# Relational graph layer: normalised rows, typed edge sums, projections and residual

A Trainium2 kernel in Tile, and a series of changes to it. Each change is traced through the code, then its result is given.

The kernel normalises node rows with ReLU, sums source rows by destination and edge type, multiplies the sums by `w` and the node's own row by `wl`, and adds bias and residual. Edges are cut into units of two tiles of 128 slots. Each tile's source rows come by `gather`, or row by row through `begin_fetch`, into `msg`, and TensorE multiplies them by one-hots into one of four PSUM banks. `add_sums` adds a unit's bank into the ring `acc`, which has room for six groups of 128 nodes; finished groups are projected from a queue of `product` calls, and `finish` stores them from `rows` tiles. Tile's tracking, added dependences and the semaphores `counters` and `landings` order the engines, and `general_path` recomputes the output when the edge count does not match.

## The inputs

The reference program's inputs, by name, type and shape:

~~~text
x: float32 [12500, 256]
src: int32 [212500]
dst: int32 [212500]
edge_type_8: int32 [212500]
L0_gnn_weight: float32 [8, 256, 256]
L0_gnn_h_bias: float32 [256]
L0_gnn_loop_weight: float32 [256, 256]
~~~

## The kernel

This version passes the check below. Parts that the changes do not touch are left out, as marked.

~~~python
import dataclasses
from contextlib import ExitStack
import concourse.bass as bass
import concourse.tile as tile
from concourse import mybir
from concourse.masks import make_identity, make_lower_triangular
from concourse._compat import with_exitstack
F32 = mybir.dt.float32
BF16 = mybir.dt.bfloat16
U8 = mybir.dt.uint8
I32 = mybir.dt.int32
AF = mybir.ActivationFunctionType
ALU = mybir.AluOpType
AX = mybir.AxisListType
PSUM = bass.MemoryType.PSUM
DRAM = bass.MemoryType.DRAM
SYNC_DEP = mybir.DependencyInfo(mybir.DependencyClass.Sync, mybir.DependencyReason.DATA)
DVE = mybir.EngineType.DVE
SP = mybir.EngineType.SP
ACT = mybir.EngineType.Activation
P = 128
EPS = 1e-5
ALPHA = 0.5
XG = 4
EDGES = 271
TURN = 16
RAW = 80
SPAN = TURN * EDGES
BEFORE = 6
WIDE = 312
SHIFT = 6
LASTS = 22
PLACES = 32
TURNS = 256
NEAR = 8
WIN = 22
TAPER = 2
REACH = ((0, 13), (5, 17))
GROUP = 128
SLOTS = 6
CLEARED = 3
RING = GROUP * SLOTS
MSGS = 66
AHEAD = 64
STARTED = 24
STEEP = 2
NARROW = 170
SLOPE = 5
NEXT = 24
CLOSE = 8
SINGLE = 26
FETCH = 4
SOURCES = 32
BY_SP = (0, 2)
HOLD = 8
FAR = 40
STORE = 44
COUNTERS = 4
LANDINGS = 68
QUAD = 4
LEAD = 4
PAIR = 2
LAG = 1
BANKS = 4
DELAY = 6
REST = 3
SOON = 8
BATCH = 4
SHARED = 3
ROWS = 6
STAGED = 10
FIRST = 4
LATE = -4
PREP = 232
LOADED = 20
EARLY = 30
SETTLE = 4
ROOM = 5
SHARE = 1.15
OVERDUE = 24
REGS = 16
class Plan:
    def __init__(self, N, E):
        U = PAIR * P
        first = RAW * U
        self.NU = NU = -(-E // U) if E <= first else RAW + -(-(E - first) // EDGES)
        self.EU = E - (NU - 1) * U if E <= first else E - first - (NU - RAW - 1) * EDGES
        self.NB = NB = 1 + -(-max(0, NU - RAW) // P)
        self.NT = NU * PAIR - (1 if self.EU <= P else 0)
        self.rate = N / E * EDGES
# ... lines 91 to 113 left out
def general_path(tc, x, src, dst, etype, bias, out, h32, w, wl, ident):
    nc = tc.nc
    N, D = x.shape
    E = src.shape[0]
    KC = D // P
    R = w.shape[2] // D
    with tc.tile_pool(name="gd", bufs=1, space=DRAM) as gd, \
            tc.tile_pool(name="gc", bufs=1) as gc, \
            tc.tile_pool(name="gs", bufs=1) as gs, \
            tc.tile_pool(name="gp", bufs=1, space=PSUM) as gp:
        hx = gd.tile([N * R, D], F32, name="hx")
        acc = gd.tile([N + P, D], F32, name="gacc")
        before = gc.tile([P, P], F32, name="before")
        make_lower_triangular(nc, before, val=1.0, diag=False)
        spare = gc.tile([P, 1], F32, name="spare")
        nc.gpsimd.iota(spare, pattern=[[0, 1]], base=N, channel_multiplier=1,
                       allow_small_or_imprecise_dtypes=True)
        bias_bc = gc.tile([P, D], F32, name="bias_bc")
        nc.sync.dma_start(
            bias_bc, bass.AP(tensor=bias.tensor, offset=bias.offset, ap=[[0, P], [1, D]]))
        def at(a, start, n):
            return a[start : start + n] if isinstance(start, int) else a[bass.ds(start, n)]
        def nodes(d0, n):
            hr = gs.tile([P, D], F32, name="g_hr")
            nc.sync.dma_start(hr[:n], at(h32, d0, n))
            xr = gs.tile([P, D], F32, name="g_xr")
            nc.sync.dma_start(xr[:n], at(x, d0, n))
            pt = gp.tile([P, KC, P], F32, name="g_pt")
            for c in range(KC):
                nc.tensor.transpose(pt[:, c, :n], hr[:n, c * P : (c + 1) * P], ident[:n, :n])
            ht = gs.tile([P, KC, P], F32, name="g_ht")
            nc.vector.tensor_copy(ht[:, :, :n], pt[:, :, :n])
            ph = gp.tile([P, D], F32, name="g_ph")
# ... lines 147 to 151 left out
            hs = gs.tile([P, R, D], F32, name="g_hs")
            for r in range(R):
                pr = gp.tile([P, D], F32, name="g_pr")
# ... lines 155 to 161 left out
        def edges(e0, n):
            column = [[1, n], [1, 1]]
            c = {}
            for name, a in (("s", src), ("d", dst), ("t", etype)):
                i = gs.tile([P, 1], I32, name=f"g_{name}")
                nc.sync.dma_start(i[:n], at(a, e0, n).rearrange("(p q) -> p q", q=1))
                c[name] = gs.tile([P, 1], F32, name=f"g_{name}f")
                nc.vector.tensor_copy(c[name][:n], i[:n])
            row = gs.tile([P, P], I32, name="g_row")
            nc.sync.dma_start(row[:n, :n], at(dst, e0, n).unsqueeze(0).to_broadcast([n, n]))
            same = gs.tile([P, P], F32, name="g_same")
            nc.vector.tensor_copy(same[:n, :n], row[:n, :n])
            nc.vector.tensor_scalar(same[:n, :n], same[:n, :n], c["d"][:n], None, op0=ALU.is_equal)
            earlier = gs.tile([P, P], F32, name="g_earlier")
            nc.vector.tensor_mul(earlier[:n, :n], same[:n, :n], before[:n, :n])
            moved = gs.tile([P, 1], F32, name="g_moved")
            nc.vector.tensor_reduce(moved[:n], earlier[:n, :n], AX.X, ALU.max)
            away = gs.tile([P, 1], F32, name="g_away")
            nc.vector.tensor_sub(away[:n], spare[:n], c["d"][:n])
            nc.vector.tensor_mul(away[:n], away[:n], moved[:n])
            to = gs.tile([P, 1], I32, name="g_to")
            nc.vector.tensor_add(to[:n], away[:n], c["d"][:n])
            of = gs.tile([P, 1], I32, name="g_of")
            nc.vector.scalar_tensor_tensor(
                of[:n], c["s"][:n], float(R), c["t"][:n], op0=ALU.mult, op1=ALU.add)
            m = gs.tile([P, D], F32, name="g_m")
# ... lines 188 to 190 left out
            ps = gp.tile([P, D], F32, name="g_ps")
            nc.tensor.matmul(ps[:n], same[:n, :n], m[:n], start=True, stop=True)
            ss = gs.tile([P, D], F32, name="g_ss")
# ... lines 194 to 216 left out
):
    nc = tc.nc
    N, D = x.shape
    E = src.shape[0]
    R = weight.shape[0]
    KC = D // P
    C = R * WIN
# ... lines 224 to 227 left out
    NT = plan.NT
    U = PAIR * P
    NU = plan.NU
    EU = plan.EU
    NB = plan.NB
    TB, SB = (R - 1).bit_length(), SHIFT
# ... lines 234 to 237 left out
    dram = ctx.enter_context(tc.tile_pool(name="dram", bufs=1, space=DRAM))
    h32 = dram.tile([N, D], F32, name="h32")
    h32_bytes = h32.bitcast(U8).rearrange("n d -> (n d)").unsqueeze(0)
    const = ctx.enter_context(tc.tile_pool(name="const", bufs=1))
    ident = const.tile([P, P], F32, name="ident")
    eps = const.tile([P, 1], F32, name="eps")
    ones = const.tile([P, 1], F32, name="ones")
    w = const.tile([P, KC, R * D], F32, name="w")
    wl = const.tile([P, KC, D], F32, name="wl")
    low = const.tile([P, NB], F32, name="low")
    high = const.tile([P, NB], F32, name="high")
    counts = const.tile([P, NB], F32, name="counts")
    line = const.tile([P, XG * GROUP], F32, name="line")
    ones_b = const.tile([P, P], BF16, name="ones_b")
    zero = const.tile([P, 1], F32, name="zero")
    unused = const.tile([P, D], F32, name="unused")
    steps = const.tile([P, 1], F32, name="steps")
    most = const.tile([P, 1], F32, name="most")
    limit = const.tile([P, 1], F32, name="limit")
    taper = const.tile([P, 2 * PAIR], F32, name="taper")
    flag = const.tile([1, 1], I32, name="flag")
    NK = -(-(N + plan.skew) // RING)
    wraps = const.tile([P, NK], F32, name="wraps")
    def row_of(u):
        return (0, u) if u < RAW else (1 + (u - RAW) // P, (u - RAW) % P)
    NARROWED = max(0, (row_of(NU - 1)[1] + 1 - TAPER) // PAIR * PAIR)
    def reach_of(t):
        b, half, row = place_of(t)
        return REACH[half] if b < NB - 1 or NB > 1 and row < NARROWED else (0, WIN)
    def place_of(t):
        u, i = divmod(t, PAIR)
        half = 0 if PAIR * u + 1 == NT else PAIR - 1 - i
        b, row = row_of(u)
        return b, half, row
    with ExitStack() as main:
        ring = main.enter_context(tc.tile_pool(name="ringp", bufs=1))
        acc = ring.tile([P, KC, R, RING + 2 * WIN], F32, name="acc")
        ep = main.enter_context(tc.tile_pool(name="ep", bufs=1))
        rowp = main.enter_context(tc.tile_pool(name="rowp", bufs=ROWS))
        idx = main.enter_context(tc.tile_pool(name="idx", bufs=2))
        cols = main.enter_context(tc.tile_pool(name="cols", bufs=2))
        small = main.enter_context(tc.tile_pool(name="small", bufs=4))
        msgs = main.enter_context(tc.tile_pool(name="msgs", bufs=MSGS // PAIR))
        ohs = main.enter_context(tc.tile_pool(name="ohs", bufs=2 + LEAD // QUAD))
        early = main.enter_context(tc.tile_pool(name="early", bufs=1))
        marks = main.enter_context(tc.tile_pool(name="marks", bufs=1))
        selves = main.enter_context(tc.tile_pool(name="selves", bufs=SLOTS + 1))
        types = main.enter_context(tc.tile_pool(name="types", bufs=2))
        ps_e = main.enter_context(tc.tile_pool(name="ps_e", bufs=1, space=PSUM))
        banks = [ps_e.tile([P, 512], F32, name=f"ps{i}") for i in range(BANKS)]
        ps_c = main.enter_context(tc.tile_pool(name="ps_c", bufs=1, space=PSUM))
        fixed = ps_c.tile([P, 512], F32, name="fixed")
# ... lines 290 to 292 left out
        ps_d = main.enter_context(tc.tile_pool(name="ps_d", bufs=1, space=PSUM))
        pt = ps_d.tile([P, 512], F32, name="pt")
        ps_o = main.enter_context(tc.tile_pool(name="ps_o", bufs=1, space=PSUM))
        outs = [ps_o.tile([P, 2, D], F32, name=f"po{i}") for i in range(2)]
# ... lines 297 to 300 left out
        counters = [tc.alloc_semaphore(f"rows{i}") for i in range(COUNTERS)]
        fetched, summed = {}, {}
        landings = [tc.alloc_semaphore(f"landed{i}") for i in range(LANDINGS)]
# ... lines 304 to 318 left out
        def load_indices(b):
            nat = {name: ep.tile([P, WIDE + 1], I32, name=f"nat_{name}") for name in "std"}
# ... lines 321 to 330 left out
            nat["spans"] = small.tile([P, 2], I32, name="spans")
# ... lines 332 to 353 left out
        def turned(got, cols, to):
# ... lines 355 to 359 left out
            return [lambda: shared(
                turn, [(2, lambda: nc.vector.tensor_copy(to(), pt[:, :U]))], wait=SETTLE)]
        def work_tile(got, name, tag, dtype=F32):
            got[name] = ep.tile(
                [P, U if tag == 3 else WIDE], dtype, tag=f"work{tag}", name=name)
            return got[name]
        def core(got, name):
            return got[name][:, BEFORE : BEFORE + EDGES]
        def kept_sources(b, got):
            def keep():
                single[b] = idx.tile([P, P], I32, name="single")
                nc.vector.tensor_single_scalar(
                    single[b], got["sf"][:, :P], float(D * 4), op=ALU.mult)
            return [keep]
        def compacted(got, bit, bits, n):
            def step(k):
                m = work_tile(got, "moves", 5, I32)[:, :n]
                nc.vector.tensor_single_scalar(
                    m, packed[:, :n], 1 << (bit + k), op=ALU.bitwise_and)
                nc.vector.copy_predicated(
                    packed[:, : n - (1 << k)], m[:, 1 << k :], packed[:, 1 << k : n])
            return [lambda k=k: step(k) for k in range(bits)]
        def sources(b, got):
            if b == 0:
                def copy():
                    nc.vector.tensor_copy(work_tile(got, "sf", 2)[:, :U], got["s"][:, :U])
                return [copy, *turned(
                    got, "sf", lambda: gidx.setdefault(b, idx.tile([P, U], I32, name="gidx")))]
            def rises():
                nc.vector.tensor_tensor(
                    work_tile(got, "rise", 0), got["d"][:, 1:], got["d"][:, :WIDE], op=ALU.subtract)
            def spans():
                got["from_"] = small.tile([P, 1], F32, name="from_")
                nc.vector.tensor_tensor(got["from_"], got["spans"][:, 0:1], steps, op=ALU.add)
                got["kept"] = small.tile([P, 1], F32, name="kept")
# ... lines 395 to 399 left out
            def stays():
                nc.vector.tensor_scalar(
                    work_tile(got, "stay", 1), got["rise"], 0.0, None, op0=ALU.is_equal)
                firsts[b] = small.tile([P, 1], F32, name="firsts")
                nc.vector.tensor_copy(firsts[b], got["d"][:, BEFORE : BEFORE + 1])
            def shifts():
                nc.vector.scalar_tensor_tensor(
                    work_tile(got, "code", 2), got["d"][:, :WIDE], got["from_"], got["stay"],
                    op0=ALU.subtract, op1=ALU.mult)
            def codes():
                nc.vector.scalar_tensor_tensor(
                    got["code"], got["code"], float(R), got["t"][:, :WIDE], op0=ALU.mult, op1=ALU.add)
            def packs():
                nc.vector.scalar_tensor_tensor(
                    packed, got["s"][:, :WIDE], float(1 << (TB + SB)), got["code"],
                    op0=ALU.mult, op1=ALU.add)
# ... lines 416 to 425 left out
            return [rises, spans, stays, shifts, codes, packs, *compacted(got, TB, SB, WIDE), unpacks,
                    *turned(got, "sf", lambda: gidx.setdefault(b, idx.tile([P, U], I32, name="gidx"))),
                    *kept_sources(b, got)]
        def last_edges(b, got):
            if b == 0:
                return []
            def selves_():
                nc.vector.tensor_tensor(
                    work_tile(got, "same", 5)[:, :EDGES], core(got, "s"), core(got, "d"),
                    op=ALU.is_equal)
            def ends():
                nc.vector.scalar_tensor_tensor(
                    work_tile(got, "end", 2)[:, :EDGES], core(got, "rise"), 1.0, got["same"][:, :EDGES],
                    op0=ALU.is_equal, op1=ALU.mult)
            def moves():
                nc.vector.scalar_tensor_tensor(
                    core(got, "rise"), core(got, "d"), firsts[b], line[:, :EDGES],
                    op0=ALU.subtract, op1=ALU.subtract)
            def codes():
                nc.vector.scalar_tensor_tensor(
                    core(got, "rise"), core(got, "rise"), -2.0 * R, core(got, "t"),
                    op0=ALU.mult, op1=ALU.add)
            def packs():
                nc.vector.scalar_tensor_tensor(
                    packed[:, :EDGES], core(got, "rise"), 1.0, got["end"][:, :EDGES],
                    op0=ALU.add, op1=ALU.mult)
            def number():
                got["ends"] = small.tile([P, 1], F32, name="number")
                nc.vector.tensor_reduce(got["ends"], got["end"][:, :EDGES], AX.X, ALU.add)
                stops[b] = small.tile([P, 1], F32, name="ends")
                nc.vector.tensor_tensor(stops[b], firsts[b], got["ends"], op=ALU.add)
            def kept():
# ... lines 458 to 460 left out
                loops[b] = small.tile([P, 2, PLACES + LASTS], BF16, name="loops")
# ... lines 462 to 465 left out
            def begins():
                at = small.tile([P, LASTS], I32, name="at")
# ... lines 468 to 476 left out
        def columns(b, got):
# ... lines 478 to 480 left out
            def bases():
                if b == 0:
                    got["first"] = got["d"][:, 0:1]
                else:
                    up = small.tile([P, 1], I32, name="up")
                    nc.vector.tensor_single_scalar(
                        up, got["rest"][:, 0:1], TB, op=ALU.logical_shift_right)
                    got["first"] = small.tile([P, 1], F32, name="first")
                    nc.vector.tensor_tensor(got["first"], up, got["from_"], op=ALU.add)
                got["base"] = small.tile([P, 1], F32, name="base")
# ... lines 491 to 520 left out
            def offs():
                off = small.tile([P, 1], F32, name="off")
                nc.vector.tensor_tensor(off, got["from_"], got["base"], op=ALU.subtract)
                got["add"] = small.tile([P, PAIR], F32, name="add")
# ... lines 525 to 529 left out
            def fits():
                fit = got["fit"] = small.tile([P, 1], F32, name="fit")
# ... lines 532 to 534 left out
                far = small.tile([P, 4], F32, name="far")
# ... lines 536 to 546 left out
            def there():
                nc.vector.tensor_scalar(
                    work_tile(got, "there", 1)[:, :U], line[:, :U], got["kept"], None, op0=ALU.is_lt)
# ... lines 550 to 555 left out
            def to():
                for i, (h, _, n) in enumerate(halves):
                    nc.vector.scalar_tensor_tensor(
# ... lines 559 to 561 left out
                        op0=ALU.is_le, op1=ALU.mult)
            def final():
                nc.vector.tensor_tensor(
                    got["col"][:, :U], got["col"][:, :U], got["there"][:, :U], op=ALU.mult)
            def valid():
                nc.vector.tensor_scalar(
                    got["there"][:, :U], got["col"][:, :U], 0.0, None, op0=ALU.is_gt)
            def sum_():
                got["valid"] = small.tile([P, 1], F32, name="valid")
                nc.vector.tensor_reduce(got["valid"], got["there"][:, :U], AX.X, ALU.add)
# ... lines 572 to 576 left out
            if b == 0:
                return [
                    *kept_sources(b, got), bases, plain, plain_from, plain_to, plain_typed, plain_final, plain_sum, *turned(
                        got, "col", lambda: col.setdefault(b, cols.tile([P, U], F32, name="cols")))]
            return [bases, offs, fits, there, moved, to, final, valid, sum_, all_,
                    *turned(got, "col", lambda: col.setdefault(b, cols.tile([P, U], F32, name="cols")))]
        def places(b, got):
            def wraps_():
                got["wrapped"] = small.tile([P, NK], F32, name="wrapped")
                nc.vector.tensor_scalar(
                    got["wrapped"], wraps, got["base"][:, 0:1], None, op0=ALU.is_lt)
            def turns():
                got["turns"] = small.tile([P, 1], F32, name="turns")
                nc.vector.tensor_reduce(got["turns"], got["wrapped"], AX.X, ALU.add)
            def position():
                got["pos"] = small.tile([P, 1], F32, name="pos")
# ... lines 593 to 596 left out
            def turn():
                nc.tensor.transpose(pt[0:1, :P], got["pos"], ident)
            def keep():
                place[b] = small.tile([1, P], I32, name="offs")
                nc.vector.tensor_copy(place[b], pt[0:1, :P])
            return [wraps_, turns, position, lambda: shared(turn, [(2, keep)], wait=SETTLE)]
        def verdict(got):
            def count():
                got["count"] = small.tile([P, 1], F32, name="count")
                nc.vector.tensor_reduce(got["count"], counts, AX.X, ALU.add)
            def total():
                nc.tensor.matmul(pt[0:1, 0:1], got["count"], ones, start=True, stop=True)
            def differs():
                nc.vector.tensor_scalar(flag, pt[0:1, 0:1], float(E), None, op0=ALU.not_equal)
            def compare():
                shared(total, [(2, differs)], wait=SETTLE)
            return [count, compare]
        place = {}
        jobs, active, writes, background = [], [], [], []
        done = {"norm": 0, "weights": False, "late": [], "tile": None, "free": 0, "step": False}
        def shared(first, then, ready=lambda: True, wait=0):
            if done["tile"] is None:
                first()
                for _, f in then:
                    f()
                return
            jobs.append((first, list(then), ready, done["tile"] + wait, done["step"]))
        def advance(t):
            if active:
                at, f, _ = active[0]
                if t is None and writes:
                    writes.pop(0)[2]()
                elif (t is None or at <= t) and not writes:
                    active.pop(0)
                    f()
                    if not active:
                        done["free"] = done["tile"] + ROOM
                return
            for k, (first, then, ready, at, of_step) in enumerate(jobs):
                if ready() and (t is None or max(at, done["free"]) <= t):
                    jobs.pop(k)
                    first()
                    active.extend((done["tile"] + d, f, of_step) for d, f in then)
                    return
        def step():
            while held():
                advance(None)
            done["step"] = True
            background.pop(0)[1]()
            done["step"] = False
        def held():
            return any(j[-1] for j in active) or any(j[-1] for j in jobs)
# ... lines 649 to 659 left out
        def rows_of(a, i):
            d, k, n = pieces[i]
            return a[d : d + k * n].rearrange("(k p) d -> p k d", p=n)
        bunch = []
        def moments(rows_, n, then, begun=None):
            if not bunch:
                bunch.append(small.tile([P, 2 * BATCH, 6], F32, name="stats") if begun is None else begun)
# ... lines 667 to 675 left out
            bunch.append(([], n, then))
        def moments_by_scalar(stats, rows_, first):
            n = len(rows_)
            slots = stats[:, first : first + n, :]
# ... lines 680 to 688 left out
        def close():
# ... lines 690 to 693 left out
            rows_ = [(row, n) for r, n, _ in parts for row in r]
            k = len(rows_)
            halves = stats[:, :k, :].rearrange("p k (h c) -> p k h c", h=2)
            both = small.tile([P, 2 * BATCH, 3], F32, name="both")
            nc.vector.tensor_tensor(both[:, :k, :], halves[:, :, 0, :], halves[:, :, 1, :], op=ALU.add)
            spread = small.tile([P, 2 * BATCH], F32, name="spread")
            nc.vector.tensor_tensor(
                spread[:, :k], halves[:, :, 0, 1], halves[:, :, 1, 1], op=ALU.subtract)
            nc.vector.scalar_tensor_tensor(
                spread[:, :k], spread[:, :k], D / 4.0, spread[:, :k], op0=ALU.mult, op1=ALU.mult)
            nc.vector.tensor_tensor(spread[:, :k], spread[:, :k], both[:, :k, 2], op=ALU.add)
            rstd = small.tile([P, 2 * BATCH], F32, name="rstd")
            nc.scalar.activation(rstd[:, :k], spread[:, :k], AF.Sqrt, bias=eps, scale=1.0 / D)
            shift = small.tile([P, 2 * BATCH], F32, name="shift")
            def after():
                nc.vector.reciprocal(rstd[:, :k], rstd[:, :k])
                nc.vector.scalar_tensor_tensor(
                    shift[:, :k], both[:, :k, 1], -0.5, rstd[:, :k], op0=ALU.mult, op1=ALU.mult)
                for j, (row, n) in enumerate(rows_):
                    nc.scalar.activation(
                        row, row, AF.Relu, bias=shift[:n, j : j + 1], scale=rstd[:n, j : j + 1])
                for _, _, then in parts:
                    if then is not None:
                        then()
            return [after]
        xts = {}
        def load_rows(i):
            if i < len(pieces):
                _, k, n = pieces[i]
                j = i % STAGED - ROWS
                if j < 0:
                    xts[i] = rowp.tile([P, XG, D], F32, tag="rows", name="xt")
# ... lines 726 to 728 left out
        def norm_rows(i):
            d, k, n = pieces[i]
            xt = xts.pop(i)
            def rest():
                nc.sync.dma_start(rows_of(h32, i), xt[:n, :k, :])
                if i > 1:
                    load_rows(i + STAGED - 2)
            moments([xt[:n, j, :] for j in range(k)], n, rest)
        def room(t):
            both = msgs.tile([P, PAIR, D], F32, name="msg")
            for i in range(PAIR):
                msg[t + i] = both[:, i, :]
        def single_rows(t):
            return (t % SINGLE == SINGLE - 1 and t + 2 * NEAR < NT
                    and state["h32"] is not None and t // QUAD * QUAD >= state["h32"] + LATE + AHEAD)
        def begin_fetch(t):
            if t not in msg:
                room(t - t % PAIR)
            fetched[t] = len(fetched)
            for k, r in enumerate(range(0, P, SOURCES)):
                engine = SP if k in BY_SP else ACT
                fetches[engine].append((
                    done["tile"] + HOLD,
                    lambda r=r, engine=engine: load_sources(t, r, engine)))
        def gather(t):
            if t % PAIR == 0 and t not in msg:
                room(t)
            if t % QUAD:
                kind[t] = kind[t - 1]
            else:
                kind[t] = "h" if state["h32"] is not None and t >= state["h32"] + LATE else "x"
            table = {"h": h32, "x": x}[kind[t]]
            b, i, u = place_of(t)
            if single_rows(t) and t not in fetched and t - done["tile"] >= FAR:
                begin_fetch(t)
            if t in fetched:
                return
            at = i * P + u
            of = direct[:, i : i + 1] if t < PAIR else gidx[b][:, at : at + 1]
            i = nc.gpsimd.indirect_dma_start(
                out=msg[t], out_offset=None, in_=table[:, :],
                in_offset=bass.IndirectOffsetOnAxis(ap=of, axis=0))
            if kind[t] == "h":
                n = landed[t] = len(landed)
                i.then_inc(landings[n % LANDINGS], 16)
                tc.no_tile_sem_insts.add(i.ins.name)
                tc.add_to_no_dep_group(f"landed{t}", i.ins)
            if "unit" in latest:
                tc.add_manual_dep(
                    i.ins, latest["unit"], SYNC_DEP, reason="no faster than the sums")
        def goal(t):
            lead = max(NEXT, AHEAD - max(0, t - NARROW) // SLOPE)
            lead = min(lead, max(CLOSE, (NT - t) // SLOPE))
            return min(t + lead + 1, STARTED + STEEP * (t // PAIR * PAIR))
        def load_sources(t, r0, engine):
# ... lines 784 to 790 left out
            def fetch_row(i, v):
# ... lines 792 to 796 left out
                if i == 0 and k >= COUNTERS:
                    tc.add_manual_dep(
# ... lines 799 to 801 left out
        def fetch(n):
            for list_ in fetches.values():
                for _ in range(n):
                    if list_ and list_[0][0] <= done["tile"]:
                        list_.pop(0)[1]()
        def onehots(t):
            n = min(QUAD, NT - t)
            o = ohs.tile([P, QUAD // PAIR, PAIR, C], F32, tag="oh", name="oh")
# ... lines 810 to 831 left out
        def edge_sums(t):
# ... lines 833 to 839 left out
            first, width = (R * n for n in reach_of(t))
            end = t == NT - 1 or i == PAIR - 1
            free = added.get(t // PAIR - BANKS)
            if i == 0 and free is not None and latest["pe"] is not None:
                tc.add_manual_dep(latest["pe"], free.name, SYNC_DEP, reason="bank is free")
            if i == 0 and latest["pe"] is not None:
                tc.add_manual_dep(latest["pe"], made[t], SYNC_DEP, reason="one-hots are made")
# ... lines 847 to 850 left out
            for c in range(KC):
                j = nc.tensor.matmul(
                    ps[:, c, first : first + width], m[:, c * P : (c + 1) * P], o[:, :width],
# ... lines 854 to 871 left out
        def add_sums(u, ps):
            empty = []
            for g in range(1, plan.NG):
                if plan.first[g] == u:
                    while plan.first[g] and (g, "slot") not in zeroed:
                        advance(None)
                    empty += [zeroed.pop(k) for k in [k for k in zeroed if k[0] == g]]
            a = acc[:, :, :, bass.ds(offsets.pop(u), WIN)]
            a = dataclasses.replace(a, dep_tracking_offset=order)
            ps = ps.rearrange("p c (d r) -> p c r d", r=R)
            i = nc.vector.tensor_tensor(a, a, ps, op=ALU.add)
            added[u] = i.ins
            for j in empty:
                tc.add_manual_dep(i.ins, j.name, SYNC_DEP, reason="columns are empty")
        def slot(g):
            return (plan.starts[g] + plan.skew) % RING, plan.ends[g] - plan.starts[g]
# ... lines 888 to 892 left out
        def turn_nodes(g, pool):
# ... lines 894 to 900 left out
            def keep():
                got["self", g] = pool.tile([P, KC, GROUP], F32, name="self_t")
                nc.vector.tensor_copy(got["self", g][:, :, :n], pst[:, :, :n])
# ... lines 904 to 917 left out
            def write():
                for r in range(R):
                    writes.append((g, 0.42, lambda r=r: own(r)))
            shared(turn, [(2, write), (2, keep)], lambda: q in typed)
        def mark(q):
            while any(b not in listed for b in plan.blocks[q]):
                step()
            marked[q] = []
            for k, b in enumerate(plan.blocks[q]):
                m = marks.tile([P, 2, XG * GROUP], BF16, tag=f"mark{k}", name="mark")
                for i, edge in enumerate((firsts[b], stops[b])):
                    in_run("marks", nc.vector.tensor_scalar(
                        m[:, i, :], line, edge, float(-plan.starts[XG * q]),
                        op0=ALU.subtract, op1=ALU.is_ge), b == plan.blocks[q][-1] and i == 1)
                marked[q].append((b, m))
        def find_types(q):
            def find():
                parts = [(b, m, i) for b, m in marked.pop(q) for i in range(2)]
                for b, m, i in parts:
                    in_run("types", nc.tensor.matmul(
                        pt[: PLACES + LASTS], loops[b][:, i, :], m[:, i, :],
                        start=(b, m, i) == parts[0], stop=(b, m, i) == parts[-1]),
                        (b, m, i) == parts[-1])
            def kinds_of():
                of = marks.tile([P, 2, XG * GROUP], BF16, tag="mark0", name="of")
                nc.vector.tensor_tensor(
                    of[:LASTS, 0, :].rearrange("p (h n) -> p h n", n=TURNS),
                    pt[PLACES : PLACES + LASTS, :].rearrange("p (h n) -> p h n", n=TURNS),
                    line[PLACES : PLACES + LASTS, :TURNS].unsqueeze(1).to_broadcast(
                        [LASTS, XG * GROUP // TURNS, TURNS]), op=ALU.is_equal)
                nc.vector.tensor_tensor(
                    of[:LASTS, 1, :], of[:LASTS, 0, :], pt[:LASTS, :], op=ALU.mult)
                marked[q] = of[:LASTS, 1, :]
            shared(find, [(2, kinds_of)])
            def spread():
                nc.tensor.matmul(pt, ones_b[:LASTS], marked.pop(q), start=True, stop=True)
            def types_of():
                typed[q] = types.tile([P, XG * GROUP], BF16, name="types")
                nc.vector.tensor_copy(typed[q], pt)
            shared(spread, [(1, types_of)], lambda: q in marked, wait=SETTLE)
        got = {}
        def shorts(q):
            return int(plan.ends[XG * q] - plan.starts[XG * q] < P)
        def load_groups(name, table, q):
            if XG * q >= plan.NG:
                return
            groups = list(range(XG * q, min(plan.NG, XG * (q + 1))))
            rows_ = got[name, q] = rowp.tile([P, XG, D], F32, tag="rows", name=f"{name}r")
            short = shorts(q)
            for g in groups[:short]:
                n = plan.ends[g] - plan.starts[g]
                nc.sync.dma_start(rows_[:n, g % XG, :], table[plan.starts[g] : plan.ends[g]])
            if groups[short:]:
                nc.sync.dma_start(
                    rows_[:, short : len(groups), :],
                    table[plan.starts[groups[short]] : plan.ends[groups[-1]]].rearrange(
                        "(k p) d -> p k d", p=P))
# ... lines 975 to 984 left out
                def turned_nodes():
                    turn, keep, _ = turn_nodes(g, early)
                    shared(turn, [(2, keep)])
# ... lines 988 to 991 left out
        def wrap(g):
            i = nc.vector.tensor_add(
                acc[:, :, :, 0:WIN], acc[:, :, :, 0:WIN], acc[:, :, :, RING : RING + WIN])
            tc.add_manual_dep(i.ins, added[plan.last[g]].name, SYNC_DEP, reason="sums complete")
            nc.vector.memset(acc[:, :, :, RING : RING + WIN], 0.0)
        def behind(i):
            tc.add_manual_dep(i.ins, latest["unit"], SYNC_DEP, reason="behind the last edges")
        def group_work(g):
# ... lines 1000 to 1003 left out
            def biased(g):
                q, k = divmod(g, XG)
                n = plan.ends[g] - plan.starts[g]
                rows_ = got["x", q]
                nc.vector.tensor_add(rows_[:n, k, :], rows_[:n, k, :], outs[g % 2][:n, 1, :])
            def product(r, c, g=g):
# ... lines 1010 to 1024 left out
                if (r, c) == (R, 0) and g < 2:
                    tc.add_manual_dep(i.ins, done["bias"], SYNC_DEP, reason="one engine at a time")
                if r < R and first_dep[0]:
                    first_dep[0] = False
                    tc.add_manual_dep(i.ins, added[plan.last[g]].name, SYNC_DEP, reason="sums complete")
            def finish():
                finished.add(g)
                q, k = divmod(g, XG)
                rows_ = got["x", q]
                if g != final:
                    biased(g)
                nc.vector.tensor_add(rows_[:n, k, :], rows_[:n, k, :], got["out", g][:n])
                if final is not None and g in (final - 2, final - 1):
                    alone = rows_[:n, k, :]
                    stores.append((NT, lambda: behind(nc.sync.dma_start(out[d0 : d0 + n], alone))))
                elif XG * (q + 2) >= plan.NG or n < P:
                    nc.sync.dma_start(out[d0 : d0 + n], rows_[:n, k, :])
                elif k == XG - 1:
                    first = plan.starts[XG * q + shorts(q)]
                    to, of = out[first : d0 + n].rearrange("(k p) d -> p k d", p=P), rows_[:, shorts(q) :, :]
                    stores.append((done["tile"] + STORE, lambda: nc.sync.dma_start(to, of)))
                b = g + SLOTS
                q, k = divmod(b, XG)
                if b < plan.NG:
                    if q < plan.typed:
                        clear(b)
                    else:
                        begin(b)
                if q + 1 >= plan.typed and XG * (q + 1) < plan.NG:
                    if k == max(XG // 4, SLOTS - XG * q):
                        load_groups("h", h32, q + 1)
                    if k == XG - 2:
# ... lines 1057 to 1059 left out
            def last():
                done["late"].append((done["tile"] + REST, finish))
            work = []
            for r in [R, *range(R)] if g != final else range(R):
                for c in range(KC):
                    work.append((0.55, lambda r=r, c=c: product(r, c)))
            work.append((0.0, last))
            if final is not None and g == final - 1:
                work = [(0.55, lambda c=c: product(R, c, final)) for c in range(KC)] + work
                work.append((0.0, lambda: biased(final)))
            return work
        with tc.manual_schedule():
            load = prepare(0)
            direct = const.tile([P, PAIR], I32, name="direct")
# ... lines 1074 to 1079 left out
            iota_i = marks.tile([P, XG * GROUP], I32, tag="mark0", name="iota_i")
            nc.gpsimd.iota(iota_i, pattern=[[1, XG * GROUP]], base=0, channel_multiplier=0)
            tid = small.tile([P, NB], I32, name="tid")
            nc.gpsimd.iota(tid[:, 0:1], pattern=[[0, 1]], base=0, channel_multiplier=1)
            nc.gpsimd.iota(tid[:, 1:], pattern=[[P, NB - 1]], base=RAW, channel_multiplier=1)
            for k in range(NK):
                nc.gpsimd.memset(wraps[:, k : k + 1], (k + 1) * RING - plan.skew - 0.5)
            nc.vector.memset(eps, EPS)
            nc.vector.memset(ones, 1.0)
            nc.vector.memset(ones_b, 1.0)
            nc.vector.memset(zero, 0.0)
            head = len(sources(0, {}))
            for t in range(PAIR):
                gather(t)
            for f in load[1 : 1 + head]:
                f()
            for t in range(PAIR, min(STARTED, NT)):
                gather(t)
            gathered = min(STARTED, NT)
            for bound, lines in ((low, plan.low), (high, plan.high)):
                whole = small.tile([P, NB], I32, name="whole")
                f = small.tile([P, NB], F32, name="bound_f")
                nc.vector.tensor_scalar(f, tid, *lines[0], op0=ALU.mult, op1=ALU.add)
                for a, b in lines[1:]:
                    other = small.tile([P, NB], F32, name="bound_o")
# ... lines 1105 to 1113 left out
            turn = small.tile([P, 1], I32, name="turn")
# ... lines 1115 to 1122 left out
            wide = small.tile([P, 1], F32, name="wide")
# ... lines 1124 to 1145 left out
            def load_weights():
                bias_in = got["bias"] = rowp.tile([P, XG, D], F32, tag="rows", name="biasr")[:, 0, :]
                nc.sync.dma_start(
                    bias_in, bass.AP(tensor=bias.tensor, offset=bias.offset, ap=[[0, P], [1, D]]))
                for c in range(KC):
                    nc.sync.dma_start(
                        w[:, c, :].rearrange("p (r o) -> p r o", r=R),
                        weight[:, c * P : (c + 1) * P, :].rearrange("r p o -> p r o"))
                    nc.sync.dma_start(wl[:, c, :], loop_weight[c * P : (c + 1) * P, :])
            def scale_weights():
                for o in outs:
                    i = nc.vector.tensor_copy(o[:, 1, :], got["bias"])
                done["bias"] = i.ins.name
                for c in range(KC):
                    nc.scalar.mul(w[:, c, :], w[:, c, :], scale)
                    nc.scalar.mul(wl[:, c, :], wl[:, c, :], loop_scale)
                done["weights"] = True
            def norms_end(t):
                state["h32"] = t + AHEAD
                load_weights()
                background.append((t + 6, scale_weights))
                background.sort(key=lambda a: a[0])
            def blocks_ahead(t):
                for b in range(1, NB):
                    if t == max(0, PAIR * (RAW + P * (b - 1)) - PREP):
                        for k, f in enumerate(prepare(b) if b > 1 else ahead):
                            if b > 1 or k:
                                background.append((t + ((LOADED if b > 1 else EARLY) + k if k else 0), f))
                        background.sort(key=lambda a: a[0])
            begun = {}
            def raw(t, n):
                return [t + i for i in range(n) if kind.get(t + i) == "x"]
# ... lines 1178 to 1183 left out
            def begin_batch(t):
                ts = raw(t, 2 * BATCH)
                if len(ts) == 2 * BATCH and not begun:
                    begun[t] = small.tile([P, 2 * BATCH, 6], F32, name="stats")
                    moments_by_scalar(begun[t], [msg[i] for i in ts[-SHARED:]], len(ts) - SHARED)
            queue = []
            def issue(t):
                budget = total = 0.0
                for _, until, c, _ in queue:
                    total += c
                    budget = max(budget, total / max(1, until - t) + 1e-9)
                while queue and (budget > 0 and t >= queue[0][0] or t >= queue[0][1]):
                    _, _, c, f = queue.pop(0)
                    budget -= c
                    f()
            waiting = []
            credit = 0.0
            late = done["late"]
# ... lines 1202 to 1204 left out
            for t in range(0, 2 * BATCH, BATCH):
                after += batch(t)
                while len(after) > 1:
                    after.pop(0)()
            for t in range(0, min(NT, LEAD + 1), QUAD):
                onehots(t)
            for t in range(NT):
                done["tile"] = t
                if t + FAR >= gathered and single_rows(t + FAR):
                    begin_fetch(t + FAR)
                while gathered < min(NT, goal(t)):
                    gather(gathered)
                    gathered += 1
                while stores and stores[0][0] <= t:
                    stores.pop(0)[1]()
                fetch(FETCH)
                blocks_ahead(t)
                credit = min(0.0, credit) + SHARE - (0.52 if t % PAIR else 0.0)
                for f in after:
                    f()
                after = []
                if t % BATCH == BATCH - 1:
                    if done["norm"] < len(pieces):
                        after = batch(t + 1 + BATCH)
                    elif done["scaled"] <= t + 1 + 2 * BATCH:
# ... lines 1230 to 1261 left out
                if active:
                    advance(t)
                if not active:
                    advance(t)
                while (background and background[0][0] <= t and not held()
                       and (credit > 0 or background[0][0] <= t - OVERDUE)):
                    step()
                    credit -= 0.65
                if t < NT - SOON * PAIR:
                    issue(t)
                if t % PAIR == PAIR - 1 or t == NT - 1:
                    waiting.append((t // PAIR, ps))
                while waiting and (len(waiting) > LAG or t >= NT - SOON * PAIR):
                    u, ps = waiting.pop(0)
                    add_sums(u, ps)
                    while (next_group < plan.NG and plan.last[next_group] <= u
                           and (done["weights"] or (NT <= 400 and done["norm"] == len(pieces)))):
                        g = next_group
                        while background and NT <= 400:
                            step()
                        until = PAIR * (plan.first[g + SLOTS] - 3) - REST if g + SLOTS < plan.NG else NT - 1
                        ready = t + max(0, min(DELAY, NT - 1 - t - 2 * DELAY))
                        if g >= plan.NG - SOON:
                            ready = t
                        until = max(ready, min(until, ready + int(GROUP / plan.rate * PAIR)))
                        if g >= plan.NG - SOON:
                            until = min(until, ready + DELAY)
                        if g and g % SLOTS == 0:
                            wrap(g)
# ... lines 1291 to 1294 left out
                        for c, f in work:
                            queue.append((ready, until, c, f))
                        next_group += 1
                if t >= NT - SOON * PAIR:
                    issue(t)
            while background:
                step()
            while held():
                advance(None)
            while stores:
                stores.pop(0)[1]()
            state["general"] = nc.values_load(flag[0:1, 0:1], min_val=0, max_val=1)
            while queue or late:
                if late:
                    late.pop(0)[1]()
                else:
                    queue.pop(0)[3]()
                while stores:
                    stores.pop(0)[1]()
    with tc.If(state["general"]):
        general_path(tc, x, src, dst, etype, bias, out, h32, w, wl, ident)
_INS = ['x', 'src', 'dst', 'edge_type_8', 'L0_gnn_weight', 'L0_gnn_h_bias', 'L0_gnn_loop_weight']
def kernel(**inputs):
# ... lines 1318 to 1324 left out
    for name in _INS:
        a = _np.ascontiguousarray(inputs[name])
        arrays[f"in_{name}_dram"] = a
        args.append(nc.dram_tensor(f"in_{name}_dram", a.shape, _mybir.dt.from_np(a.dtype), kind="ExternalInput").ap())
    shape = tuple(inputs["x"].shape)
    args.append(nc.dram_tensor("out_0_dram", shape, _mybir.dt.float32, kind="ExternalOutput").ap())
# ... lines 1331 to 1335 left out
~~~

## The check

Each version is built for the chip and then run in the instruction-level simulator with its race detector on. The run must end, and the outputs must be finite and agree with the reference within bounds. A version can fail by a data race (a PSUM bank conflict among them), a semaphore race, a deadlock, NaN or inf, wrong values, a read of memory that it has not written, or a refusal by the build. The simulator fills memory that was never written with NaN and refuses most reads of bytes that still belong to an earlier tile. Tile gives a tile its slot at its first write; tiles of one tag take their slots in the order in which the code first writes them, while other ready work may be reordered; a deadlock over slots is found when the kernel is built.

## Change 1, to the kernel above

This one passes the check and is taken as given; some later changes start from it.

~~~diff
--- before.py
+++ after.py
@@ -74,6 +74,7 @@
 PREP = 232
 LOADED = 20
 EARLY = 30
+HELD = 30
 SETTLE = 4
 ROOM = 5
 SHARE = 1.15
@@ -703,7 +704,7 @@
                 spread[:, :k], spread[:, :k], D / 4.0, spread[:, :k], op0=ALU.mult, op1=ALU.mult)
             nc.vector.tensor_tensor(spread[:, :k], spread[:, :k], both[:, :k, 2], op=ALU.add)
             rstd = small.tile([P, 2 * BATCH], F32, name="rstd")
-            nc.scalar.activation(rstd[:, :k], spread[:, :k], AF.Sqrt, bias=eps, scale=1.0 / D)
+            nc.scalar.activation(rstd[:, :k], spread[:, :k], AF.Sqrt, bias=eps, scale=1.0 / (D * scale**2))
             shift = small.tile([P, 2 * BATCH], F32, name="shift")
             def after():
                 nc.vector.reciprocal(rstd[:, :k], rstd[:, :k])
@@ -1034,9 +1035,9 @@
                 if g != final:
                     biased(g)
                 nc.vector.tensor_add(rows_[:n, k, :], rows_[:n, k, :], got["out", g][:n])
-                if final is not None and g in (final - 2, final - 1):
+                if final is not None and g != final and done["tile"] >= NT - HELD:
                     alone = rows_[:n, k, :]
-                    stores.append((NT, lambda: behind(nc.sync.dma_start(out[d0 : d0 + n], alone))))
+                    stores.append((NT, lambda: nc.sync.dma_start(out[d0 : d0 + n], alone)))
                 elif XG * (q + 2) >= plan.NG or n < P:
                     nc.sync.dma_start(out[d0 : d0 + n], rows_[:n, k, :])
                 elif k == XG - 1:
@@ -1053,7 +1054,7 @@
                 if q + 1 >= plan.typed and XG * (q + 1) < plan.NG:
                     if k == max(XG // 4, SLOTS - XG * q):
                         load_groups("h", h32, q + 1)
-                    if k == XG - 2:
+                    if k == XG - 2 + (q + 1 == plan.typed):
                         mark(q + 1)
                     if k == XG - 1:
                         find_types(q + 1)
@@ -1084,7 +1085,7 @@
             nc.gpsimd.iota(tid[:, 1:], pattern=[[P, NB - 1]], base=RAW, channel_multiplier=1)
             for k in range(NK):
                 nc.gpsimd.memset(wraps[:, k : k + 1], (k + 1) * RING - plan.skew - 0.5)
-            nc.vector.memset(eps, EPS)
+            nc.vector.memset(eps, EPS / scale**2)
             nc.vector.memset(ones, 1.0)
             nc.vector.memset(ones_b, 1.0)
             nc.vector.memset(zero, 0.0)
@@ -1157,8 +1158,8 @@
                     i = nc.vector.tensor_copy(o[:, 1, :], got["bias"])
                 done["bias"] = i.ins.name
                 for c in range(KC):
-                    nc.scalar.mul(w[:, c, :], w[:, c, :], scale)
-                    nc.scalar.mul(wl[:, c, :], wl[:, c, :], loop_scale)
+                    if loop_scale != scale:
+                        nc.scalar.mul(wl[:, c, :], wl[:, c, :], loop_scale / scale)
                 done["weights"] = True
             def norms_end(t):
                 state["h32"] = t + AHEAD
@@ -1215,7 +1216,7 @@
                 while gathered < min(NT, goal(t)):
                     gather(gathered)
                     gathered += 1
-                while stores and stores[0][0] <= t:
+                while t < NT - HELD and stores and stores[0][0] <= t:
                     stores.pop(0)[1]()
                 fetch(FETCH)
                 blocks_ahead(t)
@@ -1302,7 +1303,7 @@
             while held():
                 advance(None)
             while stores:
-                stores.pop(0)[1]()
+                behind(stores.pop(0)[1]())
             state["general"] = nc.values_load(flag[0:1, 0:1], min_val=0, max_val=1)
             while queue or late:
                 if late:
@@ -1310,7 +1311,7 @@
                 else:
                     queue.pop(0)[3]()
                 while stores:
-                    stores.pop(0)[1]()
+                    behind(stores.pop(0)[1]())
     with tc.If(state["general"]):
         general_path(tc, x, src, dst, etype, bias, out, h32, w, wl, ident)
 _INS = ['x', 'src', 'dst', 'edge_type_8', 'L0_gnn_weight', 'L0_gnn_h_bias', 'L0_gnn_loop_weight']
~~~

## Change 2, on top of change 1

This one passes the check and is taken as given; a later change starts from it.

~~~diff
--- before.py
+++ after.py
@@ -49,6 +49,7 @@
 NEXT = 24
 CLOSE = 8
 SINGLE = 26
+TIGHT = (389, 1489)
 FETCH = 4
 SOURCES = 32
 BY_SP = (0, 2)
@@ -739,8 +740,17 @@
             both = msgs.tile([P, PAIR, D], F32, name="msg")
             for i in range(PAIR):
                 msg[t + i] = both[:, i, :]
+        def in_turn(t):
+            if t < TIGHT[0]:
+                return t % SINGLE == SINGLE - 1
+            if t < TIGHT[1]:
+                return (t - TIGHT[0]) % (2 * SINGLE - PAIR) in (0, SINGLE - PAIR)
+            return (t - TIGHT[1]) % (SINGLE + PAIR) == 0
+        def filled(t):
+            _, half, _ = place_of(t)
+            return min(P, EU - half * P) if t // PAIR == NU - 1 and NB > 1 else P
         def single_rows(t):
-            return (t % SINGLE == SINGLE - 1 and t + 2 * NEAR < NT
+            return ((t == NT - 1 or in_turn(t) and t + 2 * NEAR < NT)
                     and state["h32"] is not None and t // QUAD * QUAD >= state["h32"] + LATE + AHEAD)
         def begin_fetch(t):
             if t not in msg:
@@ -849,9 +859,10 @@
                 k = fetched[t]
                 j = nc.tensor.wait_ge(counters[k % COUNTERS], 16 * P * (k // COUNTERS + 1))
                 tc.declare_fence(j.ins, group=f"rows{t}")
+            used = filled(t)
             for c in range(KC):
                 j = nc.tensor.matmul(
-                    ps[:, c, first : first + width], m[:, c * P : (c + 1) * P], o[:, :width],
+                    ps[:, c, first : first + width], m[:used, c * P : (c + 1) * P], o[:used, :width],
                     start=(i == 0 and c == 0), stop=(end and c == KC - 1), skip_group_check=True)
                 if t in landed and c == 0:
                     n = landed[t]
~~~

## Change 3, on top of change 1

~~~diff
--- before.py
+++ after.py
@@ -49,6 +49,7 @@
 NEXT = 24
 CLOSE = 8
 SINGLE = 26
+TIGHT = (389, 1489)
 FETCH = 4
 SOURCES = 32
 BY_SP = (0, 2)
@@ -740,7 +741,7 @@
             for i in range(PAIR):
                 msg[t + i] = both[:, i, :]
         def single_rows(t):
-            return (t % SINGLE == SINGLE - 1 and t + 2 * NEAR < NT
+            return (t % SINGLE == 6 and t + 2 * NEAR < NT
                     and state["h32"] is not None and t // QUAD * QUAD >= state["h32"] + LATE + AHEAD)
         def begin_fetch(t):
             if t not in msg:
~~~

The change makes `single_rows` choose tiles with `t % SINGLE == 6` instead of `SINGLE - 1`, and adds a constant `TIGHT` that the shown code does not use. Two things are to be checked: whether each wait on `counters` covers all rows of its own fetch when a semaphore is reused, and whether the offsets in `single[b]` belong to the half that `place_of` gives each chosen tile.

`begin_fetch` numbers each fetch with `fetched[t] = len(fetched)`, so fetch k uses semaphore k % 4. A fetch is 128 rows in four parts of `SOURCES` = 32, at 16 counts a row: 2,048 counts, and `edge_sums` waits for `16 * P * (k // COUNTERS + 1)`. None of this depends on the residue. Chosen tiles stay 26 apart, so a semaphore comes round after 104 tiles, against a head start of at most `AHEAD` = 64 tiles. The waits cover their fetches.

`SINGLE` and `PAIR` are both even, so every t with `t % SINGLE == 6` is even. `place_of` then gives i = 0 and `PAIR - 1 - i` = 1; the exception for a lone last tile is shut out by `t + 2 * NEAR < NT`. `kept_sources` fills `single[b]` from `got["sf"][:, :P]`, the 128 offsets of half 0. Half 1's sources stand in columns 128 to 255, where `gather` finds them in `gidx` at `i * P + u`, and `single[b]` has no such columns. Each chosen tile receives half 0's rows, while its destinations and types belong to half 1. The sums are finite and wrong.

Verdict: it gives wrong values.

Result: the version gave wrong values.

~~~text
output 0 (12500, 256): relative error 1.562e-01 (under 2e-2 is asked for); farthest at (8497, 115): 2.78080415725708 for 17.919673919677734
~~~

## Change 4, on top of change 1

~~~diff
--- before.py
+++ after.py
@@ -48,7 +48,7 @@
 SLOPE = 5
 NEXT = 24
 CLOSE = 8
-SINGLE = 26
+SINGLE = 25
 FETCH = 4
 SOURCES = 32
 BY_SP = (0, 2)
@@ -740,7 +740,7 @@
             for i in range(PAIR):
                 msg[t + i] = both[:, i, :]
         def single_rows(t):
-            return (t % SINGLE == SINGLE - 1 and t + 2 * NEAR < NT
+            return (t % SINGLE == 6 and t + 2 * NEAR < NT
                     and state["h32"] is not None and t // QUAD * QUAD >= state["h32"] + LATE + AHEAD)
         def begin_fetch(t):
             if t not in msg:
~~~

The change sets `SINGLE` to 25 and makes `single_rows` choose tiles with `t % SINGLE == 6`. Two things are to be checked: whether `place_of` gives every chosen tile the half whose source offsets `kept_sources` stores in `single[b]`, and whether the `msg` tile that `room` makes for a chosen tile's pair gets its slot without waiting on a later release.

The chosen tiles are t = 25k + 6. The step 25 is odd, so their parity alternates: 181 is odd, 206 even, 231 odd, 256 even. `place_of` sets i = t % 2 and half = `PAIR - 1 - i`, so odd tiles have half 0 and even tiles half 1. `kept_sources` multiplies `got["sf"][:, :P]` by `float(D * 4)`: `single[b]` has 128 columns, the row offsets of half 0 alone. `gather` would take half 1 from column `i * P + u` of the 256-column `gidx`, but it returns early for a tile in `fetched`. Every second chosen tile is therefore filled with source rows of its pair's other half, while its edges keep the destinations and types of half 1.

`msgs` has `MSGS // PAIR` = 33 slots. `goal` reaches 64 tiles ahead at most, so tiles t to t + 64 lie in 33 pairs, and a fetch begun `FAR` = 40 ahead lies within that span once the lead shrinks. A new pair's slot comes from a pair whose matmuls stand earlier in the code, so nothing circles. The run ends, with wrong sums for the edges of the even chosen tiles.

Verdict: it gives wrong values.

Result: the version gave wrong values.

~~~text
output 0 (12500, 256): relative error 1.141e-01 (under 2e-2 is asked for); farthest at (9565, 127): 11.513749122619629 for -3.3756511211395264
~~~

## Change 5, on top of change 2

~~~diff
--- before.py
+++ after.py
@@ -775,10 +775,11 @@
             if t in fetched:
                 return
             at = i * P + u
+            n = filled(t)
             of = direct[:, i : i + 1] if t < PAIR else gidx[b][:, at : at + 1]
             i = nc.gpsimd.indirect_dma_start(
-                out=msg[t], out_offset=None, in_=table[:, :],
-                in_offset=bass.IndirectOffsetOnAxis(ap=of, axis=0))
+                out=msg[t][:n], out_offset=None, in_=table[:, :],
+                in_offset=bass.IndirectOffsetOnAxis(ap=of[:n], axis=0))
             if kind[t] == "h":
                 n = landed[t] = len(landed)
                 i.then_inc(landings[n % LANDINGS], 16)
~~~

The change makes `gather` fetch only the first `filled(t)` rows of `msg[t]`, using the same number of offsets from `direct` or `gidx`. Two things are to be checked: whether no instruction reads a partition of `msg[t]` at or past `filled(t)`, and whether the shortened gather still brings its semaphore in `landings` to the count that the matmul in `edge_sums` awaits.

`filled(t)` is below 128 only in unit `NU - 1` with `NB > 1`. The matmul in `edge_sums` reads `m[:used, ...]` with `used = filled(t)`, the count that `gather` now writes; row p still takes the offset in partition p of `of`. The new `n` is used before `n = landed[t] = len(landed)` replaces it. The other readers are the normalisation batches, and `raw` admits only tiles of kind "x". Kind "h" begins 60 tiles after `norms_end`. `acc` holds six groups, `add_sums` waits for a cleared slot that `finish` hands on, and in a run over 400 tiles group work needs `done["weights"]`, set after `norms_end`. So `norms_end` falls among the first groups, and the last unit is kind "h". No unwritten partition is read.

The gather is issued from GpSimd with `then_inc(landings[n % LANDINGS], 16)`. The Trainium skill's page "DMA: Bandwidth & Descriptors" states that on this path all 16 engines post their increment whatever the transfer's shape. With fewer rows, as with 128, the semaphore rises by 16, so the awaited count is reached.

Verdict: it passes the check.

Result: the version passed the check.

## Change 6, to the kernel above

~~~diff
--- before.py
+++ after.py
@@ -1267,11 +1267,17 @@
                        and (credit > 0 or background[0][0] <= t - OVERDUE)):
                     step()
                     credit -= 0.65
-                if t < NT - SOON * PAIR:
-                    issue(t)
+                budget = total = 0.0
+                for _, until, c, _ in queue:
+                    total += c
+                    budget = max(budget, total / max(1, until - t) + 1e-9)
+                while queue and (budget > 0 and t >= queue[0][0] or t >= queue[0][1]):
+                    _, _, c, f = queue.pop(0)
+                    budget -= c
+                    f()
                 if t % PAIR == PAIR - 1 or t == NT - 1:
                     waiting.append((t // PAIR, ps))
-                while waiting and (len(waiting) > LAG or t >= NT - SOON * PAIR):
+                while waiting and (len(waiting) > LAG or t == NT - 1):
                     u, ps = waiting.pop(0)
                     add_sums(u, ps)
                     while (next_group < plan.NG and plan.last[next_group] <= u
@@ -1282,7 +1288,7 @@
                         until = PAIR * (plan.first[g + SLOTS] - 3) - REST if g + SLOTS < plan.NG else NT - 1
                         ready = t + max(0, min(DELAY, NT - 1 - t - 2 * DELAY))
                         if g >= plan.NG - SOON:
-                            ready = t
+                            ready = min(ready, t + 1)
                         until = max(ready, min(until, ready + int(GROUP / plan.rate * PAIR)))
                         if g >= plan.NG - SOON:
                             until = min(until, ready + DELAY)
@@ -1295,22 +1301,16 @@
                         for c, f in work:
                             queue.append((ready, until, c, f))
                         next_group += 1
-                if t >= NT - SOON * PAIR:
-                    issue(t)
             while background:
                 step()
             while held():
                 advance(None)
-            while stores:
-                stores.pop(0)[1]()
             state["general"] = nc.values_load(flag[0:1, 0:1], min_val=0, max_val=1)
             while queue or late:
                 if late:
                     late.pop(0)[1]()
                 else:
                     queue.pop(0)[3]()
-                while stores:
-                    stores.pop(0)[1]()
     with tc.If(state["general"]):
         general_path(tc, x, src, dst, etype, bias, out, h32, w, wl, ident)
 _INS = ['x', 'src', 'dst', 'edge_type_8', 'L0_gnn_weight', 'L0_gnn_h_bias', 'L0_gnn_loop_weight']
~~~

The change issues queued group work at one place per tile, flushes `waiting` fully only at `NT - 1`, caps `ready` for the last groups at `t + 1`, and removes the loops that empty `stores` after the tile loop. Two things are to be checked: whether each group's products read `acc` only after its last `add_sums`, and whether every entry appended to `stores` is issued before the kernel ends.

A group's work enters `queue` only inside the loop that follows `add_sums(u, ps)`, under `plan.last[next_group] <= u`. The issue loop now stands before that point in each tile, so it meets such entries one tile later. `product` also ties the group's first product over `acc` to `added[plan.last[g]]`. At t = NT - 1 the last unit joins `waiting`, which is then emptied, and `while queue or late` drains the rest. Products read complete sums.

`finish` does not store groups `final - 2` and `final - 1`. It appends `(NT, lambda: behind(nc.sync.dma_start(out[d0 : d0 + n], alone)))` to `stores`. The one loop left that empties the list tests `stores[0][0] <= t`, and `for t in range(NT)` ends at NT - 1, so a key of NT never satisfies it. Both later loops over `stores` are deleted, also the one that followed a `finish` called from `late`. These lambdas are never called, so outside `general_path` no DMA is built for the two groups' rows of `out`, 128 rows each. That output memory was never written, and the simulator holds NaN there.

Verdict: it produces NaN or inf.

Result: the version produced NaN or inf.

~~~text
output 0 (12500, 256): relative error nan (under 2e-2 is asked for); farthest at (12116, 0): nan for -8.421937942504883; 65536 of 3200000 elements are not finite
~~~
